# A change to a kernel

A Trainium2 kernel in Tile for eight cores. Each change is traced through the code before it is run; then its result is given, and at the end why.

## The inputs

From the reference program:

~~~python
kernel_name = 'mk_adj_resnorm_d4_adj_r2_f6f165'
~~~

The reference program's inputs, by name, type and shape, before any split over the cores:

~~~text
x: bfloat16 [4096, 128]
adj: bfloat16 [4096, 4096]
L0_gnn_W1: bfloat16 [128, 128]
L0_gnn_f1: bfloat16 [4096]
L0_gnn_W2: bfloat16 [128, 128]
L0_gnn_f2: bfloat16 [4096]
L1_gnn_beta: bfloat16 [1]
L2_gnn_W_msg: bfloat16 [128, 128]
L2_gnn_b_msg: bfloat16 [128]
L2_gnn_W_ih: bfloat16 [384, 128]
L2_gnn_W_hh: bfloat16 [384, 128]
L2_gnn_b_ih: bfloat16 [384]
L2_gnn_b_hh: bfloat16 [384]
L3_gnn_W_self: bfloat16 [128, 128]
L3_gnn_W_neigh: bfloat16 [128, 128]
~~~

## The kernel

This version passes the check below. Parts that the changes do not touch are left out, as marked.

~~~python
import concourse.bass as bass
from concourse import mybir
from concourse.replica_groups import CoreAddress, get_dma_mask_from_physical, logical_to_physical_core_id
F32 = mybir.dt.float32
BF16 = mybir.dt.bfloat16
ALU = mybir.AluOpType
ACT = mybir.ActivationFunctionType
ENG = mybir.EngineType
ROWS = ("core_a", "core_b", "hbm")
GROUP = [list(range(8))]
EPS = 1e-5
EPS_N = 1e-7 * EPS / (128.0 + 1e-7)
CHUNKS = ((0, 1), (1, 1), (2, 2))
# ... lines 14 to 20 left out
def kernel(tc, ins, outs):
    nc = tc.nc
    x, adj, out = ins["x"], ins["adj"], outs[0]
    V, S, T, G = nc.vector, nc.scalar, nc.tensor, nc.gpsimd
# ... lines 25 to 28 left out
    ):
        ones = const.tile([128, 128], BF16, name="ones")
        V.memset(ones[:], 1.0)
        ident = const.tile([128, 128], BF16, name="ident")
        G.affine_select(out=ident[:], in_=ones[:], compare_op=ALU.is_equal, fill=0.0, base=0,
                        pattern=[[-1, 128]], channel_multiplier=1)
# ... lines 35 to 43 left out
        def load_w(eng, *ks):
            for k in ks:
                w[k] = const.tile([128, 128], BF16, name=k)
                eng.dma_start(out=w[k][:], in_=ins[k][:, :])
# ... lines 48 to 72 left out
        xloc = const.tile([128, 4, 128], BF16, name="xloc")
        nc.sync.dma_start(out=xloc[:], in_=x[bass.ds(pid * 512, 512), :].rearrange("(p t) d -> p t d", t=4))
# ... lines 75 to 81 left out
        G.memset(brow[:], 0.0)
        nc.sync.dma_start(out=brow[0:1, :], in_=ins["L2_gnn_b_ih"][:].unsqueeze(0))
        nc.sync.dma_start(out=brow[1:2, :], in_=ins["L2_gnn_b_hh"][:].unsqueeze(0))
        AT = const.tile([128, 8, 4, 512], BF16, name="AT")
        ET = const.tile([128, 8, 4, 512], BF16, name="ET")
        sets = []
        for k in range(3):
            sets.append([const.tile([128, 8, n * 130], BF16, name="g%d_%d" % (k, c)) for c, (_, n) in enumerate(CHUNKS)])
        names = {"s1": 0, "xw2": 1, "s2": 0, "xn": 1, "x1": 2, "x2": 0, "x3": 1, "fin": 2}
        wid = {n: (130 if n in ("x1", "xw2") else 128) for n in names}
        chs = {n: (OUTS if n == "fin" else CHUNKS) for n in names}
        gfull = {n: [sets[s][c] for c in range(3)] for n, s in names.items()}
        gat = {n: [gfull[n][c][:, :, 0:chs[n][c][1] * wid[n]] for c in range(3)] for n in names if n != "fin"}
        mine = {n: [const.tile([128, chs[n][c][1], wid[n]], BF16, name="m_%s%d" % (n, c)) for c in range(3)] for n in names}
        for n in ("x2", "x3"):
            mine[n] = [mine[n][c][:] for c in range(2)] + [mine[n][2][:, k:k + 1, :] for k in range(2)]
            gat[n] = gat[n][:2] + [gfull[n][2][:, :, k * 128:(k + 1) * 128] for k in range(2)]
        gfull["fin"] = [sets[2][2], sets[0][2], sets[0][2]]
        gat["fin"] = [sets[2][2][:, :, 0:256], sets[0][2][:, :, 0:128], sets[0][2][:, :, 128:256]]
        fin_sems = [4 * list(names).index("fin") + c for c in range(3)]
        for c in range(3):
            V.memset(mine["x1"][c][:, :, 128:130], 1.0)
            V.memset(mine["xw2"][c][:, :, 128:130], 1.0)
        cc_cm = tc.collective(replica_groups=GROUP, shared_outs=[g[:] for s in sets for g in s], sems=4 * len(names))
        cc = cc_cm.__enter__()
        order = list(names)
        def gather(n, c):
            sem = cc.sems[order.index(n) * 4 + c]
            inc = cc.remote_dma_broadcast_einops(gat[n][c], mine[n][c][:, :, :].rearrange("p t d -> p (t d)"),
                                                 remote_sem=sem, repeat="R p f -> S p R f")
            cc.wait_inc(sem, inc, acquire=[gat[n][c]])
        def xj(n, c, r, tt):
            wd = wid[n]
            return gfull[n][c][:, r, tt * wd:(tt + 1) * wd]
        plan = []
        def at(t, fn, *a):
            plan.append((t, len(plan), fn, a))
        def chain(t, steps):
            for d, fn in steps:
                at(t, fn)
                t += d + 0.2
            return t
        def put(t, steps):
            for o, fn in steps:
                at(t + o, fn)
        def run():
            for t, _, fn, a in sorted(plan, key=lambda e: e[:2]):
                fn(*a)
        def greedy(ops):
            end, free, left = {}, {}, dict(ops)
            while left:
                cand = []
                for n, (prio, eng, dur, deps, fn) in left.items():
                    if all(d in end for d in deps if isinstance(d, tuple)):
                        s = free.get(eng, 0.0)
                        for d in deps:
                            if not isinstance(d, tuple):
                                s = max(s, d)
                            elif ops[d][1] != eng:
                                s = max(s, end[d] + 0.2)
# ... lines 142 to 147 stand in the diff
                    at(s, fn)
                end[n] = s + dur
                if eng:
                    free[eng] = s + dur
            return end
        pools = {}
        def open_pool(key, **kw):
            cm = tc.psum_pool(name=key, **kw)
            pools[key] = (cm, cm.__enter__())
        def close_pool(key):
            pools.pop(key)[0].__exit__(None, None, None)
        def bank(shape, dt, name):
            return pools["pp"][1].tile(shape, dt, name=name, tag="pp")
        ms = tc.manual_schedule(engines={ENG.PE, ENG.DVE, ENG.Activation, ENG.Pool})
# ... lines 162 to 164 left out
        S.activation(wtmp[:], ones[:, 0:4], ACT.Exp)
# ... lines 166 to 168 left out
        acc1 = [accp.tile([128, n * 128], F32, name="a%d" % c, tag="a%d" % c) for c, (_, n) in enumerate(CHUNKS)]
        amx = const.tile([128, 4, 512], BF16, name="amx")
        def load_tr(r, h):
            if r == 7 and h == 1:
                for g in range(2):
                    pt = bank([128, 2, 256], BF16, "pt")
                    for t in range(2):
                        for q in range(2):
                            T.transpose(pt[:, q, t * 128:(t + 1) * 128], adjn[:, r, 2 * h + t, 2 * g + q:512:4], ident[:])
                    (V.tensor_copy if g else S.copy)(AT[:, r, 2 * g:2 * g + 2, 256:512], pt[:])
                return
            pt = bank([128, 4, 256], BF16, "pt")
            for t in range(2):
                for q in range(4):
                    T.transpose(pt[:, q, t * 128:(t + 1) * 128], adjn[:, r, 2 * h + t, q:512:4], ident[:])
            o = AT[:, r, :, h * 256:(h + 1) * 256]
            if h == 0:
                V.tensor_copy(o, pt[:])
            else:
                S.copy(o, pt[:])
# ... lines 189 to 193 left out
        def load_mm(r, gs):
            for g in gs:
                t0, nt = CHUNKS[g]
                for t in range(4):
                    T.matmul(acc1[g][:], xall[:, r, t, :], AT[:, r, t, t0 * 128:(t0 + nt) * 128],
# ... lines 199 to 210 left out
        MM = 0.066
        def proj_chain(n, wt, c, accs, relu, scale):
            t0, nt = CHUNKS[c]
            h = {}
            def a():
                h["y"] = work.tile([128, nt * 128], BF16, name="yT%d" % c)
                if relu:
                    V.tensor_scalar(h["y"][:], accs[c][:], 0.0, None, ALU.max)
                elif c < 2:
                    S.copy(h["y"][:], accs[c][:])
                else:
                    V.tensor_copy(h["y"][:], accs[c][:])
            def b():
                h["p"] = bank([128, nt, 128], F32, "ps")
                for k in range(nt):
                    T.matmul(h["p"][:, k, :], h["y"][:, k * 128:(k + 1) * 128], wt[:], start=True, stop=True)
            def d():
                if scale is None:
                    V.tensor_copy(mine[n][c][:, :, 0:128], h["p"][:])
                else:
                    V.tensor_tensor(mine[n][c][:, :, 0:128], h["p"][:],
                                    scale[:, t0:t0 + nt].unsqueeze(2).to_broadcast([128, nt, 128]), ALU.mult)
                gather(n, c)
            return [(0.26, a), (0.1, b), (0.26, d)]
        at(T1, load_mm, 7, (0,))
        at(T1 + 0.26, load_mm, 7, (1,))
        at(T1 + 0.52, load_mm, 6, (2,))
        at(T1 + 1.04, load_tr, 7, 1)
        at(T1 + 2.1, load_mm, 7, (2,))
        for c, off in enumerate((0.45, 0.75, 2.8)):
            chain(T1 + off, proj_chain("s1", w["L0_gnn_W1"], c, acc1, False, f1))
        def stage(n, natural, T0, posts, width=128, seeded=None, gaps=(0, 0), planned=False):
            accs = {}
            gs = [(t * 128, 128) for t in range(4)] if natural else [(t0 * 128, k * 128) for t0, k in CHUNKS]
            def mm(g, c, r, tt, st, sp):
                if g not in accs:
                    accs[g] = accp.tile([128, width if natural else gs[g][1]], F32, name="a%d" % g, tag="a%d" % g)
                if seeded and st:
                    seeded(g, accs)
                a = AT[:, r, CHUNKS[c][0] + tt, gs[g][0]:gs[g][0] + gs[g][1]]
                st = st and not seeded
                if natural:
                    T.matmul(accs[g][:], a, gfull[n][c][:, r, tt * wid[n]:tt * wid[n] + width], start=st, stop=sp)
                else:
                    T.matmul(accs[g][:], xj(n, c, r, tt), a, start=st, stop=sp)
            t = T0
            done = []
            for c in range(3):
                if c:
                    t += gaps[c - 1]
                for g in range(len(gs)):
                    nj = 8 * CHUNKS[c][1]
                    for k in range(nj):
                        at(t, mm, g, c, k % 8, k // 8, c == 0 and k == 0, c == 2 and k == nj - 1)
                        t += gs[g][1] / 128 * MM
                    if c == 2:
                        done.append(t)
            for k, td in enumerate(done):
                (put if planned else chain)(td + (0.0 if planned else 0.2), posts(k, accs))
            return t
# ... lines 271 to 284 left out
        hold = {}
        def spread(key, src, dst):
            def a():
                d = work.tile([128, 4, 128], BF16, name="dg")
                V.tensor_tensor(d[:], ident[:].unsqueeze(1).to_broadcast([128, 4, 128]),
                                src[:].unsqueeze(2).to_broadcast([128, 4, 128]), ALU.mult)
                hold[key] = d
            def b():
                hold[key, 1] = bank([128, 512], F32, "pr")
                T.matmul(hold[key, 1][:], ones[:], hold[key][:].rearrange("p t d -> p (t d)"), start=True, stop=True)
            def c():
                V.tensor_copy(dst[:], hold[key, 1][:])
# ... lines 297 to 315 left out
        def load_big():
            hold["big"] = nc.values_load(big[0:1, 0:1], engines={ENG.PE, ENG.DVE, ENG.Activation, ENG.Pool, ENG.SP}, min_val=0, max_val=1)
        difs = {}
        def f_dif(r, h, eng):
            d = work.tile([128, 2, 512], BF16, name="dif", bufs=4)
            eng.tensor_tensor(d[:], AT[:, r, 2 * h:2 * h + 2, :], amrow[:].unsqueeze(1).to_broadcast([128, 2, 512]), ALU.subtract)
            difs[r, h] = d
        def f_exp(r, h):
            S.activation(ET[:, r, 2 * h:2 * h + 2, :], difs[r, h][:], ACT.Exp, scale=1e9)
        todo = [(r, h) for h in range(2) for r in range(8)]
        def exps(t, k, eng=V):
            for q in range(k):
                if todo:
                    rh = todo.pop(0)
                    at(t, f_dif, *rh, eng)
                    t += 0.65 if eng is V else 1.9
                    at(t + 0.15, f_exp, *rh)
# ... lines 333 to 342 left out
        def gc1():
            pw = bank([128, 8, 128], BF16, "pw")
            T.transpose(pw[:, 0, :], w["L2_gnn_W_msg"][:], ident[:])
            for g in range(3):
                T.transpose(pw[:, 1 + g, :], w["L2_gnn_W_ih"][:, g, :], ident[:])
                T.transpose(pw[:, 4 + g, :], w["L2_gnn_W_hh"][:, g, :], ident[:])
            hold["pw"] = pw
        def gc1v():
            V.tensor_copy(wT[:], hold["pw"][:, 0:7, :])
            V.tensor_scalar(cen[:], ident[:], 1.0 / 128.0, None, ALU.subtract)
            V.tensor_copy(wsi[:, 0, :], w["L3_gnn_W_neigh"][:])
            V.tensor_tensor(wsi[:, 1, :], w["L3_gnn_W_self"][:], ident[:], ALU.add)
        def gc2a():
            hold["pq"] = bank([128, 2, 128], F32, "pq")
            for k in range(2):
                T.matmul(hold["pq"][:, k, :], wsi[:, k, :], cen[:], start=True, stop=True)
        def gc2b():
            V.tensor_copy(wq[:], hold["pq"][:])
        def gc2():
            pc = bank([128, 4, 128], F32, "pc")
            T.matmul(pc[:, 0, :], cen[:], ident[:], start=True, stop=True)
# ... lines 364 to 374 left out
        at(T1 + 3.2, gc1)
        at(T1 + 3.8, rm1)
        chain(T1 + 5.5, spread("am", am, amrow))
        exps(T2 + 3.9, 1, G)
        exps(T2 + 4.1, 2)
        T3 = stage("s1", False, T2, lambda c, accs: proj_chain("xw2", w["L0_gnn_W2"], c, accs, True, None))
        def post3(t, accs):
            c = min(t, 2)
            def a():
                V.tensor_scalar(mine["s2"][c][:, t - CHUNKS[c][0], :], accs[t][:, 0:128], f2f[:, t:t + 1], None, ALU.mult)
                if t != 2:
                    gather("s2", c)
            def b():
                V.tensor_scalar(rdeg[:, t:t + 1], accs[t][:, 128:129], 1.0, None, ALU.max)
            return [(0.3, a), (0.1, b)]
        at(T3 + 1.2, bw1)
        exps(T3 + 1.6, 2, G)
        exps(T3 + 2.1, 5)
# ... lines 393 to 404 stand in the diff
            V.bn_stats(hold[key, "st"][:], z)
        def aggr(key):
            hold[key] = work.tile([128, 2], F32, name="mv", bufs=8)
            V.bn_aggr(hold[key][:], hold[key, "st"][:])
        def add_eps(o, key, eps):
            V.tensor_scalar(o, hold[key][:, 1:2], float(eps), None, ALU.add)
        def pow_(key, k):
            hold[key, "rs"] = work.tile([128, k], F32, name="rs%d" % k, bufs=6)
            G.tensor_tensor(hold[key, "rs"][:], hold[key, "ve"][:], mhalf[:, 0:k], ALU.pow)
        def ve(key, k):
# ... lines 415 to 437 stand in the diff
                else:
# ... lines 439 to 461 stand in the diff
            open_pool("sps", bufs=2, reuse_waits="tile")
            pools["att"] = (att_cm, att_cm.__enter__())
        oacc = {}
        def open_o(t):
            oacc[t] = accp.tile([128, 129], F32, name="o%d" % t, tag="a%d" % t)
        sf = const.tile([128, 512], F32, name="sf")
        mk = const.tile([128, 512], F32, name="mk")
        pb = const.tile([128, 512], BF16, name="pb")
        ptb = const.tile([128, 512], BF16, name="ptb")
        mx = const.tile([128, 8], F32, name="mx")
# ... lines 472 to 482 stand in the diff
                    n = 512 // len(rhs)
                    T.matmul(fs[:, q * n:(q + 1) * n], lhs, rhs[q], start=True, stop=True)
                V.tensor_scalar(mk[:].rearrange("p (a b) -> p a b", a=4), a, 1.0, 1e9, ALU.subtract, ALU.mult)
                V.tensor_tensor(sf[:], fs[:], mk[:], ALU.add)
            with tc.If(big != 0):
                with tc.For_i(0, 4) as t:
                    q = qT[:, bass.ds(t * 128, 128)]
                    for k in range(8):
                        c, r = k // 2, 4 * (k % 2)
                        o = max(c - 2, 0) * 128
                        masked(q, [gfull["xn"][min(c, 2)][:, r:r + 4, o:o + 128]], adjn[:, r:r + 4, bass.ds(t, 1), c:512:4].rearrange("p a o b -> p (a o) b"))
                        V.tensor_reduce(mx[:, k:k + 1], sf[:], mybir.AxisListType.X, ALU.max)
                    V.tensor_reduce(mx[:, 0:1], mx[:], mybir.AxisListType.X, ALU.max)
                    V.tensor_scalar(mx[:, 1:2], mx[:, 0:1], -1.0, None, ALU.mult)
                    V.memset(fsum[:], 0.0)
                    for k in range(8):
                        c, r = k // 2, 4 * (k % 2)
                        o = max(c - 2, 0)
                        masked(q, [gfull["xn"][min(c, 2)][:, r:r + 4, o * 128:o * 128 + 128]], adjn[:, r:r + 4, bass.ds(t, 1), c:512:4].rearrange("p a o b -> p (a o) b"))
                        S.activation(pb[:], sf[:], ACT.Exp, bias=mx[:, 1:2])
                        for a in range(4):
                            T.matmul(fs[:, a * 128:(a + 1) * 128], pb[:, a * 128:(a + 1) * 128], ident[:], start=True, stop=True)
                        V.tensor_copy(ptb[:], fs[:])
                        for a in range(4):
                            T.matmul(fo[:], ptb[:, a * 128:(a + 1) * 128], gfull["x1"][min(c, 2)][:, r + a, o * 130:o * 130 + 129], start=a == 0, stop=a == 3)
                        V.tensor_tensor(fsum[:], fo[:], fsum[:], ALU.add)
                    V.reciprocal(mx[:, 0:1], fsum[:, 128:129])
                    V.tensor_scalar(fall[:, bass.ds(t, 1), 0:129].rearrange("p o d -> p (o d)"), fsum[:], mx[:, 0:1], None, ALU.mult)
                V.memset(ET[:], 0.0)
                V.memset(qT[:], 0.0)
                for k in Ps:
                    if k not in summed:
                        V.memset(Ps[k][:], 0.0)
                for t in range(2):
                    T.matmul(oacc[t][:], ident[:], ET[:, 0, 0, 0:129], start=False, stop=True)
                    T.matmul(oacc[t][:], ident[:], fall[:, t, :], start=True, stop=False)
        units = []
        for half in range(2):
            for c in range(2):
                for r in (0, 4):
                    units.append((half * 256, 2, [(c, r + q, 0) for q in range(4)]))
            if half == 0:
                for r in (0, 2, 4, 6):
                    units.append((0, 2, [(2, r + q // 2, q % 2) for q in range(4)]))
        for t in (2, 3):
            for r in (0, 4):
                units.append((t * 128, 1, [(2, r + q // 2, q % 2) for q in range(8)]))
# ... lines 530 to 541 stand in the diff
            e = Ps[k]
            P = pools["att"][1].tile([128, len(bl), nt * 128], BF16, name="P")
            c, r, _ = bl[0]
            if c < 2:
                V.tensor_tensor(P[:], e[:], ET[:, r:r + 4, c, i0:i0 + nt * 128], ALU.mult)
            else:
                V.tensor_tensor(P[:].rearrange("p (a b) i -> p a b i", b=2), e[:].rearrange("p (a b) i -> p a b i", b=2),
                                ET[:, r:r + len(bl) // 2, 2:4, i0:i0 + nt * 128], ALU.mult)
            Ps[k] = P
        first = [True] * 4
        summed = set()
        def pv_mm(k):
            summed.add(k)
            i0, nt, bl = units[k]
            for t in range(i0 // 128, i0 // 128 + nt):
                lastu = max(q for q in range(nu) if units[q][0] <= t * 128 < units[q][0] + units[q][1] * 128)
# ... lines 558 to 589 stand in the diff
                zs[t, 1] = work.tile([128, 1], F32, name="rz", bufs=4)
                V.reciprocal(zs[t, 1][:], oacc[t][:, 128:129])
            def b(t):
# ... lines 593 to 600 stand in the diff
                zs[t, 2] = work.tile([128, 128], BF16, name="x2n", bufs=3)
                norm(zs[t, 2][:], zs[t][:], ("5", t, 1), hold[key, "rs"][:, k:k + 1])
            def zt(t):
                zs[t, 3] = scratch(t, BF16, "zt")
                T.transpose(zs[t, 3][:], zs[t][:], ident[:])
            def zc(t):
                zs[t, 4] = work.tile([128, 128], BF16, name="zT", bufs=3)
                (V.tensor_copy if t < 2 else S.copy)(zs[t, 4][:], zs[t, 3][:])
            def px(t):
                zs[t, 5] = scratch(t, F32, "px")
                T.matmul(zs[t, 5][:], zs[t, 4][:], cw[:], start=True, stop=True)
            def j(t):
                V.tensor_scalar(mine["x2"][t][:, 0, :], zs[t, 5][:], hold[key, "rs"][:, ts.index(t):ts.index(t) + 1], None, ALU.mult)
                gather("x2", t)
            def xt(t):
                zs[t, 6] = scratch(t, BF16, "xt")
# ... lines 617 to 659 stand in the diff
            h = {}
            def a():
                h["ph"] = bank([128, 128], F32, "ph")
# ... lines 663 to 669 stand in the diff
            if g not in acc6:
                acc6[g] = accp.tile([128, 128], F32, name="s6_%d" % g, tag="a%d" % g)
            T.matmul(acc6[g][:], xj("x2", min(c, 2), r, max(c - 2, 0)), AT[:, r, c, g * 128:(g + 1) * 128], start=(c, r) == (0, 0), stop=(c, r) == (3, 7))
        def gru(t):
            sl = slice(t * 128, (t + 1) * 128)
            h = {}
            def wt(key, dt):
                h[key] = work.tile([128, 128], dt, name=key, bufs=3)
                return h[key]
            def relu():
                S.activation(wt("msg", BF16)[:], acc6[t][:], ACT.Relu, bias=bmsgf[:])
            def pre():
                h["p"] = accp.tile([128, 3, 128], F32, name="gates%d" % t, tag="a%d" % (t - 1)) if 0 < t < 3 else bank([128, 3, 128], F32, "gates")
# ... lines 683 to 690 left out
            def trz():
                h["trz"] = work.tile([128, 2, 128], BF16, name="trz", bufs=3)
                S.activation(h["trz"][:], h["p"][:, 0:2, :], ACT.Tanh, scale=0.5)
            def v():
                V.tensor_tensor(wt("v", BF16)[:], h["trz"][:, 0, :], hn[:, sl], ALU.mult)
            def pv():
                T.matmul(h["p"][:, 2, :], wT[:, 3, :], h["msg"][:], start=True, stop=False)
                T.matmul(h["p"][:, 2, :], ident[:], hn[:, sl], start=False, stop=False)
                T.matmul(h["p"][:, 2, :], ident[:], h["v"][:], start=False, stop=True)
            def ozg():
                G.tensor_tensor(wt("u", BF16)[:], h["trz"][:, 1, :], x2T[:, sl], ALU.mult)
                G.tensor_scalar(wt("oz", BF16)[:], h["trz"][:, 1, :], -1.0, 1.0, ALU.mult, ALU.add)
            def nt():
                S.activation(wt("nT", BF16)[:], h["p"][:, 2, :], ACT.Tanh, bias=bin_[:])
# ... lines 705 to 707 left out
                V.tensor_tensor(wt("eT", BF16)[:], h["oz"][:], h["nT"][:], ALU.mult)
            def z3e():
                T.matmul(h["z3"][:], h["eT"][:], w3h[:], start=False, stop=True)
            def var():
                bn(h["z3"][:, 0:128], ("6", t))
            def var2():
                aggr(("6", t))
                ve(("6", t), 1)
                add_eps(hold[("6", t), "ve"][:], ("6", t), EPS)
            def x3():
                V.tensor_scalar(mine["x3"][t][:, 0, :], h["z3"][:, 128:256], hold[("6", t), "rs"][:], None, ALU.mult)
                gather("x3", t)
            def st():
# ... lines 721 to 727 stand in the diff
                "ozg": (t, "POOL", 0.64, ["trz"], ozg),
                "pv": (t, "PE", 0.2, ["v", "trz"], pv),
                "nt": (t, "ACT", 0.25, ["pv"], nt),
                "z3g": (t, "PE", 0.2, ["ozg"], z3g),
                "et": (t, "DVE", 0.13, ["ozg", "nt"], et),
                "z3e": (t, "PE", 0.2, ["et", "z3g"], z3e),
                "var": (t, "DVE", 0.2, ["z3e"], var),
                "var2": (t, "DVE", 0.4, ["var"], var2),
                "pow": (t, "POOL", 0.5, ["var2"], lambda: pow_(("6", t), 1)),
# ... lines 737 to 759 stand in the diff
        def mm7(g, c, r):
            if g not in acc7:
                acc7[g] = accp.tile([128, 128], F32, name="s7_%d" % g, tag="a%d" % g)
            T.matmul(acc7[g][:], AT[:, r, c, g * 128:(g + 1) * 128], xj("x3", min(c, 2), r, max(c - 2, 0)), start=(c, r) == (0, 0), stop=(c, r) == (3, 7))
        def post7(t):
            c = max(t - 1, 0)
            h = {}
            def a():
                h["z"] = work.tile([128, 128], F32, name="z", bufs=4)
                V.scalar_tensor_tensor(h["z"][:], acc7[t][:], rdeg[:, t:t + 1], s3[:, t, :], ALU.mult, ALU.add)
            def d():
                h["sq"] = work.tile([128, 128], F32, name="sq", bufs=2)
                ve(("7", t), 1)
                V.tensor_tensor_reduce(h["sq"][:], h["z"][:], h["z"][:], 1.0 / 128.0, EPS, ALU.mult, ALU.add, hold[("7", t), "ve"][:])
            def f():
                S.activation(mine["fin"][c][:, t - OUTS[c][0], :], h["z"][:], ACT.Copy, scale=hold[("7", t), "rs"][:])
            return {
                "z7": (t + 10, "DVE", 0.26, [("mm7", t, 3, 6), "st"], a),
                "sq7": (t + 10, "DVE", 0.26, ["z7"], d),
                "pow7": (t + 10, "POOL", 0.5, ["sq7"], lambda: pow_(("7", t), 1)),
                "fin": (t + 10, "ACT", 0.25, ["pow7"], f),
            }
        for t in range(4):
            add(t, post7(t))
            ops["arr3", t] = (0, None, 1.1, [("x3", t)], None)
        for g in range(4):
            for c in range(4):
                for r in range(0, 8, 2):
# ... lines 788 to 794 stand in the diff
                phys = [logical_to_physical_core_id(arm.logical - rank + r, arm.node_id_4) for r in range(8)]
                masks = [get_dma_mask_from_physical(p, phys[0]) for p in phys]
                first = CoreAddress.from_physical(phys[0])
                for c in cs:
                    sem = cc.sems[fin_sems[c]]
                    cc.remote_dma(gat["fin"][c][:, rank, :], mine["fin"][c][:, :, :].rearrange("p t d -> p (t d)"), remote_sem=sem,
                                  pid=first.pnc, routing_id=first.rid, dma_engine_mask=masks[rank])
                    if rank == 0:
                        cc.wait_inc(sem, sum(m.bit_count() for m in masks), acquire=[gat["fin"][c]])
        at(E6["pow7", 2] - 0.45, send, (0,))
        run()
        send((1, 2))
        for c in range(2):
            nc.sync.dma_start(out=outv[:, :, 2 * c:2 * c + 2, :],
                              in_=gfull["fin"][c][:, :, 0:256].rearrange("p r (t d) -> p r t d", d=128))
        ms.__exit__(None, None, None)
        pools["att"][0].__exit__(None, None, None)
        cc_cm.__exit__(None, None, None)
        close_pool("pp")
~~~

## The check

Each version is built for the chip and then run in the instruction-level simulator with its race detector on. The run must end, and the outputs must be finite and agree with the reference within bounds. A version can fail by a data race, a semaphore race, a deadlock, NaN or inf, wrong values, a read of memory that it has not written, or a refusal by the build. The simulator fills memory that was never written with NaN and refuses most reads of bytes that still belong to an earlier tile. Tile gives a tile its slot at its first write; tiles of one tag take their slots in the order in which the code first writes them, while other ready work may be reordered; a deadlock over slots is found when the kernel is built.

## Change 1, to the kernel above

~~~diff
--- before.py
+++ after.py
@@ -142,6 +142,7 @@
                             elif eng != "PE":
                                 s = max(s, end[d] + 0.13)
                         cand.append((round(s, 3), prio, len(cand), n))
+                assert cand, [(n, [d for d in e[3] if isinstance(d, tuple) and d not in end]) for n, e in list(left.items())[:4]]
                 s, _, _, n = min(cand)
                 _, eng, dur, _, fn = left.pop(n)
                 if fn:
@@ -393,12 +394,11 @@
         at(T2 + 5.0, gc1v)
         at(T2 + 6.1, gc2a)
         at(T2 + 6.9, gc2b)
-        at(T3 + 4.6, gc2)
         T4 = stage("xw2", True, T3, post3, width=129)
         put(T4, list(zip((-1.6, 1.0, 1.6), (fn for _, fn in spread("bw", bw, bwrow)))))
-        exps(T4 + 0.9, 1, G)
+        exps(T4 + 0.3, 1, G)
+        at(T4 + 1.2, gc2)
         at(T4 + 1.0, lambda: V.reciprocal(rdeg[:], rdeg[:]))
-        exps(T4 + 2.0, 5)
         qT = const.tile([128, 512], BF16, name="qT")
         def bn(z, key):
             hold[key, "st"] = work.tile([128, 6], F32, name="st", bufs=6)
@@ -415,23 +415,31 @@
             hold[key, "ve"] = work.tile([128, k], F32, name="ve%d" % k, bufs=6)
         def norm(o, z, key, r):
             V.tensor_scalar(o, z, hold[key][:, 0:1], r, ALU.subtract, ALU.mult)
-        def post4(t, accs):
+        ops = {}
+        def add(t, new):
+            for n, (prio, eng, d, deps, fn) in new.items():
+                ops[n, t] = (prio, eng, d, [(k, t) if isinstance(k, str) else k for k in deps], fn)
+        acc4 = {}
+        def mm4(g, c, r):
+            if g not in acc4:
+                acc4[g] = accp.tile([128, 128], F32, name="s4_%d" % g, tag="a%d" % g)
+                T.matmul(acc4[g][:], ident[:], xloc[:, g, :], start=True, stop=False)
+            T.matmul(acc4[g][:], AT[:, r, c, g * 128:(g + 1) * 128], xj("s2", min(c, 2), r, max(c - 2, 0)), start=False, stop=(c, r) == (3, 7))
+        def post4(t):
             c = min(t, 2)
             k = t - CHUNKS[c][0]
             key = ("4", t)
-            pair = ("4p", c)
             sl = slice(t * 128, (t + 1) * 128)
             h = {}
             def b():
                 aggr(key)
                 ve(key, 1)
                 add_eps(hold[key, "ve"][:], key, EPS_N)
-                if t != 3:
-                    ve(pair, 1 if t < 2 else 2)
-                add_eps(hold[pair, "ve"][:, max(t - 2, 0):max(t - 1, 1)], key, EPS)
+                ve(("4x", t), 1)
+                add_eps(hold[("4x", t), "ve"][:], key, EPS)
             def d():
                 h["xn"] = work.tile([128, 128], BF16, name="xn")
-                norm(h["xn"][:], accs[t][:], key, hold[key, "rs"][:])
+                norm(h["xn"][:], acc4[t][:], key, hold[key, "rs"][:])
             def e():
                 if t < 2:
                     h["pt"] = bank([128, 128], BF16, "ptq")
@@ -439,23 +447,42 @@
                     h["pt"] = accp.tile([128, 128], BF16, name="ptq%d" % t, tag="a%d" % (t - 2))
                 T.transpose(h["pt"][:], h["xn"][:], ident[:])
             def f():
-                (S.copy if t < 2 else V.tensor_copy)(mine["xn"][c][:, k, :], h["pt"][:])
+                V.tensor_copy(mine["xn"][c][:, k, :], h["pt"][:])
                 if t != 2:
                     gather("xn", c)
             def g():
                 V.tensor_tensor(qT[:, sl], h["pt"][:], bwrow[:, sl], ALU.mult)
             def i():
-                norm(mine["x1"][c][:, k, 0:128], accs[t][:], key, hold[pair, "rs"][:, max(t - 2, 0):max(t - 1, 1)])
+                norm(mine["x1"][c][:, k, 0:128], acc4[t][:], key, hold[("4x", t), "rs"][:])
                 if t != 2:
                     gather("x1", c)
-            o = 1.06 * (t - 3)
-            steps = [(o + 0.2, lambda: bn(accs[t][:], key)), (o + 0.53, b), (o + 0.95, lambda: pow_(key, 1)), (o + 1.65, d),
-                     (o + 2.12, e), (o + 2.4, f), (o + 2.45, g), ((-0.45, 1.3, 3.9, 4.2)[t], i)]
-            if t != 2:
-                steps.append(((-1.65, 0.45, 0, 2.95)[t], lambda: pow_(pair, 2 if t == 3 else 1)))
-            return [(a - o, fn) for a, fn in steps]
-        T5 = stage("s2", True, T4, post4, planned=True,
-                   seeded=lambda g, accs: T.matmul(accs[g][:], ident[:], xloc[:, g, :], start=True, stop=False))
+            p = t - 200
+            return {
+                "bn4": (p, "DVE", 0.2, [("mm4", t, 3, 6)], lambda: bn(acc4[t][:], key)),
+                "st4": (p, "DVE", 0.41, ["bn4"], b),
+                "pow4": (p, "POOL", 0.5, ["st4"], lambda: pow_(key, 1)),
+                "xn": (p, "DVE", 0.32, ["pow4"], d),
+                "tr4": (p, "PE", 0.07, ["xn"] + ([("x1", t - 2)] if t > 1 else []), e),
+                "cp4": (p, "DVE", 0.13, ["tr4"], f),
+                "q4": (p, "DVE", 0.13, ["cp4"], g),
+                "pow4x": (p + 0.5, "POOL", 0.5, ["st4", "pow4"], lambda: pow_(("4x", t), 1)),
+                "x1": (p + 0.5, "DVE", 0.32, ["pow4x"], i),
+            }
+        for q, (r, h2) in enumerate(todo):
+            ops["dif", q] = (-150 + q, "DVE", 0.6, [T4 + 1.0] + ([("ex", q - 3)] if q > 2 else []), lambda r=r, h2=h2: f_dif(r, h2, V))
+            ops["ex", q] = (-150 + q, "ACT", 0.95, [("dif", q)], lambda r=r, h2=h2: f_exp(r, h2))
+        nex = len(todo)
+        s2t = (T4 - 1.2, T4 - 0.1, T4 + 2.2, T4 + 2.2)
+        for g in range(4):
+            add(g, post4(g))
+            for c in range(4):
+                for r in range(0, 8, 2):
+                    ops["mm4", g, c, r] = (g - 240, "PE", 2 * MM + (MM if (c, r) == (0, 0) else 0), [T4] + ([("mm4", g, c, r - 2)] if r else [s2t[c]] + ([("mm4", g, c - 1, 6)] if c else [])),
+                                           lambda g=g, c=c, r=r: (mm4(g, c, r), mm4(g, c, r + 1)))
+        for c in range(3):
+            t = (0, 1, 3)[c]
+            ops["axn", c] = (0, None, 1.1, [("cp4", t)], None)
+            ops["ax1", c] = (0, None, 1.1, [("x1", t)], None)
         att_cm = tc.sbuf_pool(name="att", bufs=3)
         def open_att():
             close_pool("pp")
@@ -472,11 +499,9 @@
         fsum = const.tile([128, 129], F32, name="fsum")
         fall = const.tile([128, 4, 129], BF16, name="fall")
         G.memset(fall[:], 0.0)
-        def open_fall():
-            hold["fs"] = accp.tile([128, 512], F32, name="fs", tag="a2")
-            hold["fo"] = accp.tile([128, 129], F32, name="fo", tag="a3")
         def fallback():
-            fs, fo = hold["fs"], hold["fo"]
+            fs = accp.tile([128, 512], F32, name="fs", tag="a2")
+            fo = accp.tile([128, 129], F32, name="fo", tag="a3")
             big = hold["big"]
             def masked(lhs, rhs, a):
                 for q in range(len(rhs)):
@@ -530,12 +555,17 @@
         nu = len(units)
         Ps = {}
         def scores(k):
+            if k == 0:
+                open_att()
             i0, nt, bl = units[k]
             sp = pools["sps"][1].tile([128, len(bl), nt * 128], F32, name="sp", tag="sp")
             for q, (c, r, tt) in enumerate(bl):
                 T.matmul(sp[:, q, :], xj("xn", c, r, tt), qT[:, i0:i0 + nt * 128], start=True, stop=True)
+            Ps[k] = sp
+        def expo(k):
+            i0, nt, bl = units[k]
             e = pools["att"][1].tile([128, len(bl), nt * 128], BF16, name="e")
-            S.activation(e[:], sp[:], ACT.Exp)
+            S.activation(e[:], Ps[k][:], ACT.Exp)
             Ps[k] = e
         def mask(k):
             i0, nt, bl = units[k]
@@ -558,32 +588,25 @@
                 o = t * 128 - i0
                 if t not in oacc:
                     open_o(t)
-                    T.matmul(oacc[t][:], ident[:], fall[:, t, :], start=True, stop=False)
-                    first[t] = False
+                    if t > 1:
+                        T.matmul(oacc[t][:], ident[:], fall[:, t, :], start=True, stop=False)
+                        first[t] = False
                 for q, (c, r, tt) in enumerate(bl):
                     T.matmul(oacc[t][:], Ps[k][:, q, o:o + 128], gfull["x1"][c][:, r, tt * 130:tt * 130 + 129],
                              start=first[t], stop=(k == lastu and q == len(bl) - 1))
                     first[t] = False
-        TA = T5 + 1.0
-        UN = 1.06
-        FB = TA + UN * 5 + 0.6
-        tk = lambda k: TA + UN * k
-        at(TA - 0.1, open_att)
-        at(tk(2) + 0.35, open_o, 0)
-        at(tk(2) + 0.35, open_o, 1)
-        at(tk(2) + 0.35, open_fall)
-        at(FB, fallback)
         at(T4 + 1.5, load_big)
-        for k in range(nu):
-            at(tk(k), scores, k)
-            if k < nu - 1:
-                at(tk(k) + 1.75, mask, k)
-                at(tk(k) + 2.52, pv_mm, k)
-        T6 = tk(nu - 1) + 3.05
+        for k, (i0, nt, bl) in enumerate(units):
+            c = bl[0][0]
+            need = [("axn", c)] + [("q4", t) for t in range(i0 // 128, i0 // 128 + nt)]
+            ops["sc", k] = (k - 100, "PE", 0.53, need + ([("exp", k - 2)] if k > 1 else []), lambda k=k: scores(k))
+            ops["exp", k] = (k - 100, "ACT", 0.92, [("sc", k)] + ([("mask", k - 3)] if k > 2 else []), lambda k=k: expo(k))
+            ops["mask", k] = (k - 100, "DVE", 0.6, [("exp", k)] + [("ex", q) for q in range(nex)][:nex if c == 2 or True else 0] + ([("apv", k - 3)] if k > 2 else []), lambda k=k: mask(k))
+            ops["apv", k] = (k - 102.5, "PE", 0.53, [("mask", k), ("ax1", c)] + ([("q4", 2), ("q4", 3)] if k == 0 else []), lambda k=k: pv_mm(k))
         x2T = const.tile([128, 512], BF16, name="x2T")
-        def post5(T0, ts, slack=0.0):
-            n = len(ts)
-            key = ("5", ts[0])
+        def post5(t):
+            ts = (t,)
+            key = ("5", t)
             zs = {}
             def a(t):
                 zs[t] = work.tile([128, 128], BF16, name="z5", bufs=4)
@@ -593,8 +616,7 @@
                 c = min(t, 2)
                 V.scalar_tensor_tensor(zs[t][:], oacc[t][:, 0:128], zs[t, 1][:], mine["x1"][c][:, t - CHUNKS[c][0], 0:128], ALU.mult, ALU.add)
             def d(k):
-                if k == 0:
-                    ve(key, n)
+                ve(key, 1)
                 add_eps(hold[key, "ve"][:, k:k + 1], ("5", ts[k], 1), EPS)
             def e(k):
                 t = ts[k]
@@ -617,43 +639,32 @@
                 T.transpose(zs[t, 6][:], zs[t, 2][:], ident[:])
             def xc(t):
                 V.tensor_copy(x2T[:, t * 128:(t + 1) * 128], zs[t, 6][:])
-            if n == 1:
-                t, = ts
-                def stats():
-                    aggr(("5", t, 1))
-                    d(0)
-                return {
-                    "a": (-3, "DVE", 0.07, [("pv5", t)], lambda: a(t)),
-                    "b": (-3, "DVE", 0.26, ["a"], lambda: b(t)),
-                    "zt": (-3, "PE", 0.07, ["b"], lambda: zt(t)),
-                    "zc": (-3, "ACT", 0.25, ["zt"], lambda: zc(t)),
-                    "px": (-3, "PE", 0.07, ["zc"], lambda: px(t)),
-                    "bn": (-3, "DVE", 0.2, ["b"], lambda: bn(zs[t][:], ("5", t, 1))),
-                    "stats": (-3, "DVE", 0.33, ["bn"], stats),
-                    "pow5": (-3, "POOL", 0.5, ["stats"], lambda: pow_(key, 1)),
-                    "j": (-3, "DVE", 0.2, ["px", "pow5"], lambda: j(t)),
-                    "arr": (-3, None, 1.1, ["j"], None),
-                    "xn": (t - 2.5, "DVE", 0.13, ["pow5"], lambda: e(0)),
-                    "xt": (t - 2.5, "PE", 0.07, ["xn", T6 + 0.1], lambda: xt(t)),
-                    "xc": (t - 2.5, "DVE", 0.13, ["xt"], lambda: xc(t)),
-                }
-            for k, t in enumerate(ts):
-                at(T0 + 0.08 * k, a, t)
-                at(T0 + 0.25 + 0.3 * k, b, t)
-                at(T0 + 0.65 + 0.3 * k, lambda t: bn(zs[t][:], ("5", t, 1)), t)
-                at(T0 + 1.0 + 0.3 * k, lambda t: aggr(("5", t, 1)), t)
-                at(T0 + 1.2 + 0.3 * k, d, k)
-                o = T0 + 0.8 + 0.3 * k + slack
-                for q, (dt_, fn) in enumerate(((0, zt), (0.4, zc), (0.7, px), (1.8, j), (2.1, e), (2.5, xt), (2.9, xc))):
-                    at(o + dt_, fn, k if fn is e else t)
-            at(T0 + 1.45 + 0.3 * (n - 1), pow_, key, n)
+            def stats():
+                aggr(("5", t, 1))
+                d(0)
+            p, p2 = (t - 3, t - 2.5) if t > 1 else (t - 50, t - 50)
+            c_eng, c_dur = ("ACT", 0.25) if t > 1 else ("DVE", 0.13)
+            return {
+                "a": (p, "DVE", 0.07, [("apv", (7, 7, 13, 15)[t])], lambda: a(t)),
+                "b": (p, "DVE", 0.26, ["a"], lambda: b(t)),
+                "zt": (p, "PE", 0.07, ["b"], lambda: zt(t)),
+                "zc": (p, c_eng, c_dur, ["zt"], lambda: zc(t)),
+                "px": (p, "PE", 0.07, ["zc"], lambda: px(t)),
+                "bn": (p, "DVE", 0.2, ["b"], lambda: bn(zs[t][:], ("5", t, 1))),
+                "stats": (p, "DVE", 0.33, ["bn"], stats),
+                "pow5": (p, "POOL", 0.5, ["stats"], lambda: pow_(key, 1)),
+                "j": (p, "DVE", 0.2, ["px", "pow5"], lambda: j(t)),
+                "arr": (p, None, 1.1, ["j"], None),
+                "xn5": (p2, "DVE", 0.13, ["pow5"], lambda: e(0)),
+                "xt": (p2, "PE", 0.07, ["xn5", ("close",)] if t > 1 else ["xn5", "j"], lambda: xt(t)),
+                "xc": (p2, "DVE", 0.13, ["xt"], lambda: xc(t)),
+            }
         def scratch(t, dt, name):
             return bank([128, 128], dt, name) if t > 1 and name == "xt" else accp.tile([128, 128], dt, name="%s%d" % (name, t), tag="a%d" % t)
-        post5(tk(7) + 3.2, (0, 1), 1.0)
         def close_att():
             close_pool("sps")
             open_pool("pp", bufs=4, reuse_waits="tile")
-        at(T6, close_att)
+        ops["close",] = (0, None, 0, [("exp", nu - 1)], close_att)
         hn = const.tile([128, 512], BF16, name="hn")
         def prep6(t):
             sl = slice(t * 128, (t + 1) * 128)
@@ -663,7 +674,7 @@
                 T.matmul(h["ph"][:], wT[:, 6, :], x2T[:, sl], start=True, stop=True)
             def b():
                 S.activation(hn[:, sl], h["ph"][:], ACT.Identity, scale=0.5, bias=bhn[:])
-            return {"ph": (t, "PE", 0.07, ["xc"] if t > 1 else [T6 + 0.1], a), "hn": (t, "ACT", 0.25, ["ph"], b)}
+            return {"ph": (t, "PE", 0.07, ["xc", ("close",)], a), "hn": (t, "ACT", 0.25, ["ph"], b)}
         s3 = const.tile([128, 4, 128], F32, name="s3")
         acc6 = {}
         def mm6(g, c, r):
@@ -721,7 +732,7 @@
                 S.activation(s3[:, t, :], h["z3"][:, 256:384], ACT.Copy, scale=hold[("6", t), "rs"][:])
             return {
                 "relu": (t, "ACT", 0.25, [("mm", t, 3, 6)], relu),
-                "pre": (t, "PE", 0.46, ([("relu", t - 1)] if t else [T6 + 0.1]) + (["xc"] if t > 1 else []), pre),
+                "pre": (t, "PE", 0.46, ([("relu", t - 1)] if t else [("close",)]) + ["xc"], pre),
                 "rz": (t, "PE", 0.13, ["relu", "pre"], rz),
                 "trz": (t, "ACT", 0.27, ["rz"], trz),
                 "v": (t, "DVE", 0.13, ["trz", "hn"], v),
@@ -737,23 +748,15 @@
                 "x3": (t, "DVE", 0.26, ["pow"], x3),
                 "st": (t, "ACT", 0.25, ["x3"], st),
             }
-        ops = {
-            ("mask",): (-9, "DVE", 0.6, [tk(nu - 1) + 1.45], lambda: mask(nu - 1)),
-            ("pv5", 2): (-9, None, 0, [tk(13) + 3.1], None),
-            ("pv5", 3): (-9, "PE", 0.53, [("mask",), tk(nu - 1) + 2.52], lambda: pv_mm(nu - 1)),
-        }
-        def add(t, new):
-            for n, (prio, eng, d, deps, fn) in new.items():
-                ops[n, t] = (prio, eng, d, [(k, t) if isinstance(k, str) else k for k in deps], fn)
-        for t in (2, 3):
-            add(t, post5(0, (t,)))
+        for t in range(4):
+            add(t, post5(t))
         for t in range(4):
             add(t, prep6(t))
             add(t, gru(t))
         for g in range(4):
             for c in range(4):
                 for r in range(0, 8, 2):
-                    ops["mm", g, c, r] = (g - 0.9, "PE", 2 * MM, ([("mm", g, c, r - 2)] if r else [("mm", g, c - 1, 6)] if c else [T6, ("zc", g) if 0 else ("px", g)] if g > 1 else [T6]) + ([("arr", c)] if c > 1 else []),
+                    ops["mm", g, c, r] = (g - 0.9, "PE", 2 * MM, ([("mm", g, c, r - 2)] if r else [("mm", g, c - 1, 6)] if c else [("px", g), ("xt", g), ("xc", g)] if g < 2 else [("j", g)]) + [("arr", c)],
                                           lambda g=g, c=c, r=r: (mm6(g, c, r), mm6(g, c, r + 1)))
         outv = out[:, :].rearrange("(r p t) d -> p r t d", p=128, t=4)
         acc7 = {}
@@ -788,7 +791,10 @@
                     ops["mm7", g, c, r] = (g + 10, "PE", 2 * MM, [("mm7", g, c, r - 2)] if r else [("arr3", c), ("mm7", g, c - 1, 6) if c else ("nt", g + 1) if g < 2 else ("relu", g)],
                                            lambda g=g, c=c, r=r: (mm7(g, c, r), mm7(g, c, r + 1)))
         E6 = greedy(ops)
-        print('PLAN', T6, {k: round(v-T6,2) for k,v in E6.items()})
+        FB = max(E6["sc", 5], E6["x1", 3]) + 0.01
+        assert FB < min(E6["apv", 7], E6["apv", 8])
+        at(FB, fallback)
+        print('PLAN', {k: round(v-T4,2) for k,v in E6.items()})
         def send(cs):
             for arm in tc.SwitchCoreId([ENG.Pool], n=512):
                 rank = arm.logical % 8
~~~

### Trace

1. The hunks in order.
 - `greedy` gains `assert cand`, a build-time check only.
 - `gc2` moves from `T3 + 4.6` to `T4 + 1.2` (tag pp). One Pool `exps` moves to `T4 + 0.3`, and the last `exps(..., 5)` goes.
 - `post4`/`stage("s2")` become `mm4` and greedy ops (tags a0..a3, `ve1`, `rs1`, `mv`). The paired rsqrt becomes one per tile, and `f` copies always on DVE. The remaining `dif`/`ex` become ops.
 - `open_fall` is folded into `fallback` (tags a2, a3).
 - `scores` splits off `expo`, calls `open_att` itself, and `Ps[k]` holds the PSUM tile for a while.
 - `pv_mm` seeds from `fall` only for t > 1; the explicit `open_o` calls go.
 - `post5` is per-tile for all t; `T6` is replaced by `("close",)`; `mm6` waits change; `FB` is computed after `greedy`, with an assert.

2. Can `greedy` stall on a missing key? `add` turns strings into `(k, t)`. `("apv", 7/7/13/15)`, `("axn", c)`, `("ax1", c)`, `("close",)`, `("x1", t - 2)` and `("arr", c)` for c = 0..3 are all defined. The loop sc k → exp k-2 → mask k-5 → apv k-8 only steps down in k. post5's `xn` is renamed `xn5`, so post4's `xn` survives. No cycle.

3. ET coverage. `exps` takes 1+2+2+5+1 = 11 of 16 pairs, so `todo` holds 5 and nex = 5. Each `mask` waits on all five `ex`. The Pool pair's `f_exp` is at T4+0.3+1.9+0.15 = T4+2.35, well before any mask, which needs q4 of tiles 0 and 1. Tag `dif` has 4 buffers: the Pool dif at +0.3, then dif 0..2 from +1.0. dif 3 waits for ex 0, which ends near +2.75, after the +2.35 reader has been issued. Every ET row is written and no slot is taken out of order.

4. Is `mm4` ahead of the old readers of a0..a3? Tile 3 of stage xw2 is read by post3 at T4+0.2 and T4+0.7. All `mm4` wait for T4. With priority g-240: g0 c0, c1 ends T4+1.12; g1 c0, c1 ends about +2.24; g0 c2, c3 +3.30; g1 +4.36; g2 first writes after +4.36 and g3 after about +6.5. post3 of g0 and g1 is before T4. Each new s4 tile therefore follows its predecessor's last reader. The seed is `start=True` with `ident` and `xloc`; the rest is `start=False`, stop at (3, 7). The numbers equal the old seeded stage.

5. Tag order. a0: s4_0, ptq2, o0. `tr4` 2 waits on `x1` 0, the last reader of s4_0. apv 0 waits on q4 2 and q4 3. Could apv 1, which lacks that wait, open o0 and o1 first? Matmuls of g3 outrank `sc` on PE, so sc 0 comes near T4+8.85, exp 1 ends near 11.4, and mask 1 ends past 12. g3 ends near 8.8, and tr4 3 is near 11.2, so ptq3 is written first. apv 0 becomes ready soon after q4 3, near 12.2. apv 1 is near 12.4 or later, and apv 0 holds the better priority. The margin is small, but the order of first writes holds with tr4 3 a microsecond ahead.

6. a2 and a3: s4_2, fs, o2 and s4_3, fo, o3. `FB` is past `x1` 3. apv 8, which opens o2 and o3, needs mask 8 → apv 5 → `ax1` 2 = x1 3 + 1.1, and sc 8 lies behind sc 6. apv 7 likewise needs `ax1` 2. The assert on FB holds by these dependencies.

7. Are `oacc[0]` and `oacc[1]` present at `fallback`? The explicit opens are gone, so apv 0 must be traced before FB ≥ end of sc 5. sc 5 needs `axn` 2 = cp4 3 + 1.1, and exp 3, which follows mask 0 and takes 0.92. apv 0 needs mask 0, q4 3 (just after cp4 3) and `ax1` 0, which is early. So apv 0 starts first; unit 0 has nt = 2 and opens both. No KeyError.

8. The fallback's zeroing. `Ps[5]` at FB = sc 5 end + 0.01 is the PSUM tile `sp`, since `expo(5)` comes later. `V.memset(Ps[k][:], 0.0)` is then a DVE write of fp32 to PSUM, a legal dtype per the Trainium skill's page on PSUM. exp(0) = 1 is then multiplied by the zeroed ET, giving 0. Later units see zero qT and zero ET. For t 0 and 1 the branch closes the group and restarts with `fall`; for t 2 and 3 `fall` is the seed outside the branch. When the branch is not taken, `first[t]` makes apv 0 the `start=True` write. Both paths keep the value.

9. Rotating pools. `sp` has 2 buffers: sc k waits on exp k-2. `e` and `P` have 3: exp k on mask k-3, mask k on apv k-3. `ve1` and `rs1` have 6: the seventh, ("4", 3)'s first, follows pow4 0 and xn 0 by microseconds. `mv` 8: the ninth is of stage 5 or 6, after `x1` 0. `bank` between `open_att` and `close_att`: ptq 0 and 1 precede sc 0 through q4 0 and 1; gc2 is at +1.2; `scratch` uses pp only for `xt`, t > 1, which waits on close; `ph` waits on close.

10. Stage 5 on a0 and a1: o → zt (after b) → px (after zc) → xt (after j) → s6 (after px, xt, xc). For g ≥ 2, s6 waits on j. The pp residents after close (ph, gates, z3, xt) change order: gates 0 may precede xt 2. Where z3 is allocated, and how the pool picks among four slots, is left out; the printed lines show ph and xt with readers immediately behind them.

11. Remote reuse. x2 overwrites set 0, where s2 lived. A core sends x2 tile 0 after apv 7, which acquired x1 chunk 2 from each peer. The peer sent that after acc4[3], and the skill's TensorE page has matmuls complete in program order, so its s2 reads are done. x3 over xn: x3 needs x2 tile 3 of every peer, hence apv 15, after all scores. xn over xw2: it needs s2 chunk 2, sent after the last natural matmul. Each gather keeps its own semaphore `order.index(n) * 4 + c`, so no two gathers share a wait.

12. Remaining: `rdeg` reciprocal at T4+1.0 follows T4+0.7; `bwrow` at T4+1.6 precedes q4 0 (after +3.3). DVE copying ptq from PSUM to SBUF is legal.

13. Weighing. No step ended in a fault. The riskiest new access is the first write of o0/o1 against ptq2/ptq3 and the fallback's use of `oacc`; the wait `("q4", 2), ("q4", 3)` on apv 0 and `FB = max(E6["sc", 5], E6["x1", 3]) + 0.01` close it. What stays open is a slot deadlock in pp or the hidden buffer counts. The forecast is a pass.

Verdict before the run: it passes the check (chance of passing: 66 in 100).

### Result

The version read memory that it had not written, or went out of bounds.

~~~text
concourse.bass_interp.WorkerFailure: Worker process crashed during simulation: 1 (exit code 1), 2 (exit code 1), 3 (exit code 1), 4 (exit code 1), 5 (exit code 1), 6 (exit code 1), 7 (exit code 1), 8 (exit code 1)
Worker 1 raised RuntimeError: Attempt to read data for sbuf tensor m_fin0_203 (id: 59) accessed memory that's partially uninitialized
(The other workers' errors are in this exception's `raised`, and on stderr.)
~~~

## Trying a fix

The message says that `m_fin0`, which is `mine["fin"][0]`, was read partly unwritten. `f` of `post7` fills it, as `c = max(t - 1, 0)` is 0 for tiles 0 and 1. Its reader `send((0,))` is traced at `E6["pow7", 2] - 0.45`, with no tie to `fin`. `fin` 1 starts at least 0.2 after `pow7` 1 ends. With `pow7` 2 directly behind `pow7` 1, a 0.5 op, the send falls only 0.05 after that end, so it is traced before the write and nothing orders it behind. The change's new `ops`, replanned by `greedy`, likely closed the gap that the old plan left. The repair must trace the send after both writers; `E6` has their ends, so the send line suffices. `send((1, 2))` follows `run()` and is safe.

~~~diff
--- before.py
+++ after.py
@@ -808,5 +808,5 @@
                     if rank == 0:
                         cc.wait_inc(sem, sum(m.bit_count() for m in masks), acquire=[gat["fin"][c]])
-        at(E6["pow7", 2] - 0.45, send, (0,))
+        at(max(E6["fin", 0], E6["fin", 1]), send, (0,))
         run()
         send((1, 2))
~~~

`greedy` places each `fin` at its start and returns its end, so the send now sorts after both writes of `mine["fin"][0]` and depends on them. On Pool it may land behind `pow7` 2 or ahead of `pow7` 3; neither `fin` 0 nor `fin` 1 needs a later Pool instruction, so no cycle arises. Counts and space are unchanged. The remaining risk is a race or wrong values that the crash hid, which the printed dependencies make less likely. Chance of passing: 85 in 100.

The patched version passed the check.

The check passes with one line changed, so the send's order was the only fault that it showed; the patched version was not run on a chip. The patch cures it, and no part of the change is undone. Taking the ends of `fin` rather than their starts may let another Pool operation be traced ahead of the send. That `fin` 1 was the late write, with `pow7` 2 directly behind `pow7` 1, is inferred, since the planned times are not printed.

## Why change 1 failed

The deciding rule is in the code: `run()` calls the plan sorted by time, and a read called before a write cannot depend on that write. No `ops` entry ordered the send behind `("fin", 0)` or `("fin", 1)`.

The same line stands in the kernel that passed before. There only the older computed times kept the send behind both writes.

A chip would be harmed (not run): unwritten bytes of the buffer would be sent to the group's first core (`first` is built from `phys[0]`) and copied to `out`.

The trace in hindsight. No step visited `at(E6["pow7", 2] - 0.45, send, (0,))`, although step 1 noted the change to `FB`, which stands just above the definition of `send`. Step 11 followed the remote gathers and stopped at x3; step 13 then ranked `oacc` as the riskiest access. It was assumed that a time offset unchanged in the text kept its order while the schedule under it was rebuilt.

Comparing the offset with `"fin": (t + 10, "ACT", 0.25, ["pow7"], f)` would have shown that tile 2's Pool operation says nothing about tile 1's activation. Proving the inversion required running `greedy`; seeing that nothing guarded the order did not.

Step 3's count of 11 of 16 covers only printed `exps` calls, and lines between the definition of `exps` and its first printed call are left out, so "nex = 5" was not fully established. Step 5's "sc 0 comes near T4+8.85" is false: the `mm4` operations outrank `tr4` of tile 0 on PE as well, until about T4+8.71, and `axn` 0 adds 1.1 after `cp4` 0, so `sc` 0 starts no earlier than about T4+10.6. Its later times for `exp`, `mask` and `apv` are too early as well; the order it argued for still holds, with a wider margin. Step 8 placed `FB` at "sc 5 end + 0.01"; the code takes the maximum with `E6["x1", 3]`. None of these caused this failure.

To carry over. When a change rebuilds the operations behind a computed plan, check every action placed by an offset from a planned time, edited or not: each buffer it reads must be written by calls that the plan puts earlier, by dependency, by a time taken from those writers' own entries, or by planned times that are compared again after the rebuild.
